# A change to a kernel

A Trainium2 kernel in raw Bass. Each change is traced through the code before it is run; then its result is given, and at the end why.

## The inputs

From the reference program:

~~~python
kernel_name = 'mk_gps_d2_gnn_r32_a1f4c3'
~~~

The reference program's inputs, by name, type and shape:

~~~text
x: float32 [3125, 256]
src: int32 [53125]
dst: int32 [53125]
L0_gnn_eps_down: float32 []
L0_gnn_W1_down: float32 [256, 64]
L0_gnn_lng_down: float32 [64]
L0_gnn_lnb_down: float32 [64]
L0_gnn_W2_down: float32 [64, 256]
L0_gnn_eps_up: float32 []
L0_gnn_W1_up: float32 [256, 64]
L0_gnn_lng_up: float32 [64]
L0_gnn_lnb_up: float32 [64]
L0_gnn_W2_up: float32 [64, 256]
L0_gnn_ln1_g: float32 [256]
L0_gnn_ln1_b: float32 [256]
L0_gnn_ln2_g: float32 [256]
L0_gnn_ln2_b: float32 [256]
L0_gnn_dir_emb: float32 [2, 256]
L0_mix_Wqkv: float32 [768, 256]
L0_mix_ln1_g: float32 [256]
L0_mix_ln1_b: float32 [256]
L0_mix_W1: float32 [256, 256]
L0_mix_b1: float32 [256]
L0_mix_W2: float32 [256, 256]
L0_mix_b2: float32 [256]
L0_mix_ln2_g: float32 [256]
L0_mix_ln2_b: float32 [256]
L0_ffn_gamma: float32 [256]
L0_ffn_beta: float32 [256]
L0_ffn_Wr: float32 [256, 8]
L0_ffn_br: float32 [8]
L0_ffn_W1: float32 [8, 256, 512]
L0_ffn_b1: float32 [8, 512]
L0_ffn_W2: float32 [8, 512, 256]
L0_ffn_b2: float32 [8, 256]
L1_gnn_W1: float32 [256, 256]
L1_gnn_b1: float32 [256]
L1_gnn_W2: float32 [256, 256]
L1_gnn_att_src: float32 [256]
L1_gnn_att_dst: float32 [256]
L1_gnn_b2: float32 [256]
L1_mix_Wq: float32 [256, 256]
L1_mix_Wkv: float32 [512, 256]
L1_mix_Wproj: float32 [256, 256]
L1_mix_bproj: float32 [256]
L1_ffn_gate_w: float32 [256, 16]
L1_ffn_gate_b: float32 [16]
L1_ffn_w1: float32 [16, 256, 512]
L1_ffn_w2: float32 [16, 256, 512]
L1_ffn_w3: float32 [16, 512, 256]
~~~

## The kernel

This version passes the check below. Parts that the changes do not touch are left out, as marked.

~~~python
from contextlib import ExitStack
import concourse.bass as bass
from concourse import mybir
F32 = mybir.dt.float32
F32R = mybir.dt.float32r
BF16 = mybir.dt.bfloat16
F16 = mybir.dt.float16
I32 = mybir.dt.int32
ALU = mybir.AluOpType
ACT = mybir.ActivationFunctionType
AX = mybir.AxisListType
NODES = 3125
# ... lines 13 to 15 left out
ROWS = 125
TILES = NODES // ROWS
GROUP = 5
# ... lines 19 to 34 left out
START = 4
# ... lines 36 to 57 left out
        for sem in self.sems[self.stage % 2][:count]:
# ... lines 59 to 64 left out
    def sb(self, name, shape, dt=F32):
        return self.stack.enter_context(self.nc.sbuf_tensor(f"{self.stage}_{name}", list(shape), dt))
    def ps(self, name, shape=(128, 512), dt=F32):
        return self.stack.enter_context(self.nc.psum_tensor(f"{self.stage}_{name}", list(shape), dt))
    def sem(self, name):
        assert name not in self.signals
        self.signals[name] = self.unused.pop(0)
        return self.signals[name]
# ... lines 73 to 76 left out
def layer_norm_stats(dve, nc, src, stats, mv, var_eps, n):
    for u in range(n):
        nc.vector.bn_stats(stats[:, u, :], src(u))
    dve.drain()
    for u in range(n):
        nc.vector.bn_aggr(mv[:, u, :], stats[:, u, :])
    dve.drain()
    return nc.vector.tensor_scalar(var_eps[:], mv[:, :, 1], LN_EPS, None, ALU.add)
def layer_norm_affine(dve, nc, src, out, mv, std, rstd, std_ready, value, gain, shift):
    for u in range(GROUP):
        nc.vector.scalar_tensor_tensor(out(u), src(u), mv[:, u, 0:1], gain, ALU.subtract, ALU.mult)
# ... lines 88 to 91 left out
        last = nc.vector.scalar_tensor_tensor(out(u), out(u), rstd[:, u:u + 1], shift, ALU.mult, ALU.add)
# ... lines 93 to 115 left out
        last = nc.scalar.activation(dst[:, k, 4 * ROWS:GROWS], banks[2][:, k * ROWS:(k + 1) * ROWS], fn, **more)
# ... lines 117 to 132 left out
    for step in early:
# ... lines 134 to 162 left out
def pair_rows(K, sp, g, sem):
    tiles = slice(g * GROUP, (g + 1) * GROUP)
    view = K.pair[0:2 * NODES].rearrange("(n t p) c -> n p t c", n=2, p=ROWS)
    rows_dma(sp, K.XN[:, tiles, :], view[0, :, tiles, :], sem)
    rows_dma(sp, K.Y[:, tiles, :], view[1, :, tiles, :], sem)
def front(nc, K, stage, w_y, y_width, w_kv, w_q, y_scale, x_from=None, x_landed=None, next_sems=0, edges=None):
    with ExitStack() as st:
# ... lines 170 to 173 left out
        stats, mv = m.sb("stats", (ROWS, GROUP, 6)), m.sb("mv", (ROWS, GROUP, 2))
# ... lines 175 to 235 left out
        def _(dve):
# ... lines 237 to 244 left out
            def statistics(g, b):
                if x_from is not None:
                    dve.wait_ge(x_in[b], (g - b) * 16 + 32 + START)
                elif isinstance(g, int):
                    dve.wait_ge(x_in[b], x_full + START)
                    for part in (K.XN, K.Y):
# ... lines 251 to 254 left out
                layer_norm_stats(dve, nc, lambda u: K.X[:, g * GROUP + u, :], stats, mv, var_eps,
                                 GROUP).then_inc(var_ready, 1)
            def normalise(g, b):
# ... lines 258 to 263 left out
                for u in range(GROUP):
                    last = nc.vector.tensor_scalar(xn[:, u, :], K.X[:, g * GROUP + u, :], mv[:, u, 0:1],
                                                   rstd[:, u:u + 1], ALU.subtract, ALU.mult)
                last.then_inc(xn_ready, 1)
            def group(g, b, then):
                for u in range(GROUP):
# ... lines 270 to 272 left out
                    if y_scale is None:
                        nc.vector.tensor_scalar(K.Y[:, t, 0:y_width], y, 0.0, None, ALU.add).then_inc(y_used, 1)
                    else:
                        nc.vector.tensor_scalar(K.Y[:, t, 0:y_width], y, y_scale[:, bass.ds(t, 1)], None,
# ... lines 277 to 299 left out
                if y_scale is None:
                    split3(dve, nc, K.Y[:, tiles, 0:y_width], y_rest[:],
                           [K.Yp[:, tiles, i * y_width:(i + 1) * y_width] for i in range(3)])
                else:
                    split2(dve, nc, K.Y[:, tiles, 0:y_width],
# ... lines 305 to 325 left out
        def _(pool):
# ... lines 327 to 330 left out
            def add(g, b):
# ... lines 332 to 335 left out
                nc.gpsimd.tensor_tensor(K.X[:, tiles, :], K.X[:, tiles, :], K.Y[:, tiles, :], ALU.add).then_inc(x_added, 1)
# ... lines 337 to 420 left out
class MixDown:
    def __init__(self, nc, stack, D):
        def sb(name, shape):
            return stack.enter_context(nc.sbuf_tensor("md_" + name, list(shape), F32))
# ... lines 425 to 430 left out
        self.eps1 = sb("eps1", (ROWS, 1))
# ... lines 432 to 434 left out
    def load(self, sp, sem):
# ... lines 436 to 445 left out
        sp.dma_start(self.eps1[:], D[gnn + "eps_down"].partition_broadcast(ROWS)).then_inc(sem, 16)
# ... lines 447 to 449 left out
def mix_and_down(nc, K, D):
    W, N = K.md, (TILES + 1) // 2
    WIDE = 2 * ROWS
    with ExitStack() as st:
# ... lines 454 to 459 left out
        hid = [m.sb(f"hid{i}", (ROWS, 2, 64)) for i in range(3)]
# ... lines 461 to 466 left out
        stats, mv = m.sb("stats", (ROWS, 2, 6)), m.sb("mv", (ROWS, 2, 2))
# ... lines 468 to 476 left out
        zh_done, hid_done, hid_t_done, w_done, base_done, row_done, zr_done, g_done, x1_done, xt_done, yy_done, y_done = (
            m.sem(n) for n in ("zh_done", "hid_done", "hid_t_done", "w_done", "base_done", "row_done", "zr_done",
# ... lines 479 to 484 left out
        def live(s):
            return 0 <= s < N
        def tiles(s):
            return 2 * s, min(2, TILES - 2 * s)
# ... lines 489 to 495 left out
        def _(dve):
            v = nc.vector
            v.tensor_scalar(W.eps1[:], W.eps1[:], 1.0, None, ALU.add)
            v.tensor_tensor(crow[:], W.flat[:, 0, :], W.flat[:, 1, :], ALU.add).then_inc(made, 1)
            v.memset(K.Yp[:, :, 192:256], 0.0)
            def moments(s, n, src, which):
                dve.drain()
                for u in range(n):
                    v.bn_stats(stats[:, u, :], src[:, u, :])
                dve.drain()
                for u in range(n):
                    v.bn_aggr(mv[:, u, :], stats[:, u, :])
                dve.drain()
                v.tensor_scalar(neg[which][:, s % 4, 0:n], mv[:, 0:n, 0], -1.0, None, ALU.mult)
                v.tensor_scalar(var[which][:, s % 4, 0:n], mv[:, 0:n, 1], LN_EPS, None,
                                ALU.add).then_inc(var_ready[which], 1)
            def shifts(s, which):
                n = tiles(s)[1]
                dve.wait_ge(rstd_ready[which], s + 1 + START)
                v.tensor_tensor(shift[which][:, s % 4, 0:n], neg[which][:, s % 4, 0:n], rstd[which][:, s % 4, 0:n],
                                ALU.mult).then_inc(shift_ready[which], 1)
# ... lines 517 to 544 left out
            def hidden(s):
                t, n = tiles(s)
                if s >= 3:
                    dve.wait_ge(zh_done, s - 2 + START)
                v.scalar_tensor_tensor(hid[s % 3][:, 0:n, :], K.Y[:, t:t + n, :], W.eps1[:], K.AGG[:, t:t + n, :],
                                       ALU.mult, ALU.add)
# ... lines 551 to 562 left out
            def split(s):
                t, n = tiles(s)
                dve.wait_ge(y_done, s + 1 + START)
                v.tensor_tensor(rest[s % 2][:, 0:n, :], K.Y[:, t:t + n, :], K.Yp[:, t:t + n, 0:64], ALU.subtract)
# ... lines 567 to 571 left out
            for s in range(-3, N + 6):
                if live(s + 3):
                    hidden(s + 3)
# ... lines 575 to 582 left out
                if live(s + 3):
                    moments(s + 3, tiles(s + 3)[1], hid[(s + 3) % 3], HID)
# ... lines 585 to 602 left out
        def _(act):
            def normalise(s, dst, src, which, done):
                act.wait_ge(shift_ready[which], s + 1 + START)
                for u in range(tiles(s)[1]):
                    last = nc.scalar.activation(dst[:, u, :], src[:, u, :], ACT.Identity,
                                                bias=shift[which][:, s % 4, u:u + 1],
                                                scale=rstd[which][:, s % 4, u:u + 1])
# ... lines 610 to 615 left out
            def turned(s, dst, bank, gain, ready, done):
                act.wait_ge(ready, s + 1 + START)
                wide = tiles(s)[1] * ROWS
                for k in range(KC):
                    last = nc.scalar.activation(dst[:, k, 0:wide], bank[:, k * WIDE:k * WIDE + wide], ACT.Identity,
                                                bias=W.tall[:, gain + 1, k:k + 1], scale=W.tall[:, gain, k:k + 1])
# ... lines 622 to 626 left out
            def gelu(s):
# ... lines 628 to 631 left out
                for h in range(KC):
                    last = nc.scalar.activation(ht[s % 2][:, h, 0:wide], ps_h[:, h * WIDE:h * WIDE + wide], ACT.Gelu,
                                                bias=W.b1[:, h:h + 1])
# ... lines 635 to 639 left out
            def hidden(s):
                if s >= 2:
                    act.wait_ge(hid_done, s - 1 + START)
                normalise(s, zh[s % 2], hid[s % 3], HID, zh_done)
            def hidden_turned(s):
                wide = tiles(s)[1] * ROWS
                act.wait_ge(hid_done, s + 1 + START)
                if s >= 2:
                    act.wait_ge(w_done, s - 1 + START)
                nc.scalar.activation(hid_t[s % 2][:, 0:wide], ps_s[0:64, 0:wide], ACT.Relu, bias=W.thin[:, 1:2],
                                     scale=W.thin[:, 0:1]).then_inc(hid_t_done, 1)
# ... lines 651 to 659 left out
            def narrow(s):
# ... lines 661 to 664 left out
                nc.scalar.activation(K.Y[:, t:t + n, :], y, ACT.Copy).then_inc(y_done, 1)
            for s in range(-3, N + 6):
                if live(s - 4):
                    rows_turned(s - 4)
                if live(s + 1):
                    hidden(s + 1)
# ... lines 671 to 685 left out
        def _(pool):
# ... lines 687 to 689 left out
            def wide(n, s):
                return W.wide[:, n, :].unsqueeze(1).broadcast_to([ROWS, tiles(s)[1], C])
            def root(s, which):
                n = tiles(s)[1]
                pool.wait_ge(var_ready[which], s + 1 + START)
                p.tensor_tensor(rstd[which][:, s % 4, 0:n], var[which][:, s % 4, 0:n], half[:, 0:n],
                                ALU.pow).then_inc(rstd_ready[which], 1)
# ... lines 697 to 742 left out
        def _(pe):
# ... lines 744 to 753 left out
            def turn(s, bank, src, ready, used, done):
# ... lines 755 to 757 left out
                for k in range(KC):
                    for u in range(tiles(s)[1]):
                        last = nc.tensor.transpose(bank[:, k * WIDE + u * ROWS:k * WIDE + (u + 1) * ROWS],
                                                   src[:, u, k * 128:(k + 1) * 128], K.ident_f[0:ROWS, 0:ROWS])
                last.then_inc(done, 1)
            def up(s):
# ... lines 764 to 767 left out
                for h in range(KC):
                    for k in range(KC):
                        last = nc.tensor.matmul(ps_h[:, h * WIDE:h * WIDE + wide], W.w1[:, k, h * 128:(h + 1) * 128],
                                                x1t[s % 2][:, k, 0:wide], start=(k == 0), stop=(k == KC - 1))
                last.then_inc(h_done, 1)
            def out(s):
# ... lines 774 to 776 left out
                for u in range(tiles(s)[1]):
                    bank = ps_o[0:ROWS, u * C:(u + 1) * C]
                    nc.tensor.matmul(bank, K.ones[0:1, 0:ROWS], crow[:], start=True, stop=False)
                    for k in range(KC):
                        last = nc.tensor.matmul(bank, ht[s % 2][:, k, u * ROWS:(u + 1) * ROWS], W.w2[:, k, :],
                                                start=False, stop=(k == KC - 1))
                last.then_inc(o_done, 1)
            def hidden(s):
                pe.wait_ge(zh_done, s + 1 + START)
                if s >= 1:
                    pe.wait_ge(hid_t_done, s + START)
                if s >= 6:
                    pe.wait_ge(y_done, s - 5 + START)
                for u in range(tiles(s)[1]):
                    last = nc.tensor.transpose(ps_s[0:64, u * ROWS:(u + 1) * ROWS], zh[s % 2][:, u, :],
                                               K.ident_f[0:ROWS, 0:ROWS])
                last.then_inc(hid_done, 1)
            def rows(s):
# ... lines 795 to 797 left out
                for u in range(tiles(s)[1]):
                    last = nc.tensor.matmul(ps_w[0:ROWS, u * C:(u + 1) * C], hid_t[s % 2][:, u * ROWS:(u + 1) * ROWS],
                                            W.wg[:], start=True, stop=True)
                last.then_inc(w_done, 1)
            def narrow(s):
# ... lines 803 to 806 left out
                for u in range(tiles(s)[1]):
                    for k in range(KC):
                        last = nc.tensor.matmul(ps_s[0:ROWS, 256 + u * 64:256 + (u + 1) * 64],
                                                xt[s % 2][:, k, u * ROWS:(u + 1) * ROWS], W.wy[:, k, :],
# ... lines 811 to 813 left out
            for s in range(-3, N + 6):
# ... lines 815 to 828 left out
                if live(s + 2):
                    hidden(s + 2)
class Edges:
    def __init__(self, nc, stack, banks):
        def sb(name, shape, dt=F32):
            return stack.enter_context(nc.sbuf_tensor("edges_" + name, list(shape), dt))
# ... lines 835 to 938 left out
def build_adjacency(nc, K, D):
    with ExitStack() as st:
        m = Memory(nc, st, "adj", K.banks)
        E = K.edges
# ... lines 943 to 997 left out
        def _(pool):
            K.banks.arm(pool, MIX_SEMS)
            def sums(t, b, i):
# ... lines 1001 to 1005 left out
                nc.gpsimd.tensor_tensor(K.AGG[:, t, :], two_parts[b][:], parts[b][:, 128:192], ALU.add)
# ... lines 1007 to 1168 left out
class GinUp:
    LOADS = 9
    def __init__(self, nc, stack, D):
        def sb(name, shape):
            return stack.enter_context(nc.sbuf_tensor("gu_" + name, list(shape), F32))
        self.D = D
        self.w2, self.eps1 = sb("w2", (64, C)), sb("eps1", (ROWS, 1))
        self.thin, self.wide = sb("thin", (64, 2)), sb("wide", (ROWS, 2, C))
        self.extra = sb("extra", (ROWS, 3, C))
    def load(self, sp, sem):
# ... lines 1179 to 1183 left out
        sp.dma_start(self.eps1[:], D[g + "eps_up"].partition_broadcast(ROWS)).then_inc(sem, 16)
        for n, name in enumerate(("lng_up", "lnb_up")):
            sp.dma_start(self.thin[:, n:n + 1], D[g + name + "_cols"]).then_inc(sem, 16)
        sp.dma_start(self.wide[:, 0, :], D[g + "ln2_g"].partition_broadcast(ROWS)).then_inc(sem, 16)
        sp.dma_start(self.wide[:, 1, :], D[g + "ln2_b"].partition_broadcast(ROWS)).then_inc(sem, 16)
def gin_up(nc, K):
    cuts = [(a, min(a + 500, NODES)) for a in range(0, NODES, 500)]
    W = K.gu
    with ExitStack() as st:
        m = Memory(nc, st, "up", K.banks)
        adj_t = K.adj_in + [K.QT[0:ROWS, i // 2, :].bitcast(BF16)[:, (i % 2) * NODES:(i % 2 + 1) * NODES] for i in range(4)]
        agg_t = m.sb("agg_t", (128, NODES))
        ps = [m.ps(f"ps{i}") for i in range(7)]
        arrived = [m.sem(f"in{i}") for i in range(8)]
        used, summed, moved, turned, w_in = (m.sem(n) for n in ("used", "summed", "moved", "turned", "w_in"))
        block = m.block()
        @block.gpsimd
        def _(pool):
            K.banks.arm(pool, SETTLE_SEMS)
        @block.sync
        def _(sp):
            def load(t):
                rows_dma(sp, adj_t[t % 8], K.adj_t[t:t + 1].rearrange("t p n -> (t p) n"), arrived[t % 8])
            for t in range(4, 8):
                load(t)
            W.load(sp, w_in)
            for t in range(8, TILES):
                sp.wait_ge(used, t - 7 + START)
                load(t)
            for c in range(8):
                sp.wait_ge(arrived[c], ((TILES + 7 - c) // 8 - (c < 4)) * 32 + START)
            sp.wait_ge(w_in, W.LOADS * 16 + START)
        @block.tensor
        def _(pe):
            def tile(t):
                pe.wait_ge(arrived[t % 8], (t // 8 + (t % 8 >= 4)) * 32 + START)
                for half in range(2):
                    for n, (a, z) in enumerate(cuts):
                        last = nc.tensor.matmul(ps[n][:, 0:z - a], K.Yp[:, t, half * 128:half * 128 + 128],
                                                adj_t[t % 8][:, a:z], start=(t == 0 and half == 0),
                                                stop=(t == TILES - 1 and half == 1))
                        if t == TILES - 1 and half == 1:
                            last.then_inc(summed, 1)
                if t < TILES - 1:
                    last.then_inc(used, 1)
            for t in range(TILES):
                tile(t)
            for t in range(TILES):
                pe.wait_ge(moved, ((t + 1) * ROWS + 499) // 500 + START)
                last = nc.tensor.transpose(ps[t // 4][0:ROWS, (t % 4) * 128:(t % 4) * 128 + 128],
                                           agg_t[:, t * ROWS:(t + 1) * ROWS], K.ident_f[:])
                if t % 4 == 3 or t == TILES - 1:
                    last.then_inc(turned, 1)
        @block.scalar
        def _(act):
            for i, (a, z) in enumerate(cuts):
                act.wait_ge(summed, i + 1 + START)
                nc.scalar.activation(agg_t[:, a:z], ps[i][:, 0:z - a], ACT.Copy).then_inc(moved, 1)
        @block.vector
        def _(dve):
            v = nc.vector
            dve.wait_ge(w_in, W.LOADS * 16 + START)
            v.tensor_scalar(W.eps1[:], W.eps1[:], 1.0, None, ALU.add)
# ... lines 1247 to 1252 stand in the diff
                    v.tensor_tensor(dst[:, tiles, :], dst[:, tiles, :],
                                    W.extra[:, n, :].unsqueeze(1).broadcast_to([ROWS, GROUP, C]), ALU.add)
            for i in range(7):
                n = min(4, TILES - 4 * i)
                dve.wait_ge(turned, i + 1 + START)
                v.tensor_reduce(K.AGG[:, 4 * i:4 * i + n, :],
                                ps[i][0:ROWS, 0:n * 128].rearrange("p (t i f) -> p t f i", i=2, f=64),
                                AX.X, ALU.add)
class Experts:
    def __init__(self, layer):
        self.layer = layer
        self.n = 8 if layer == 0 else 16
        self.slot_tiles = (2 * NODES + self.n * 127) // 128
        assert self.slot_tiles % 8 == 0
        self.hidden = 512
        self.ring = 8
        self.parts = 4 if layer == 0 else 3
        self.up_width = KC * self.hidden + (self.hidden // 128 if layer == 0 else 0)
        self.down_width = self.hidden // 128 * C + (C if layer == 0 else 0)
    def keep(self, stack, sb):
        self.ups = [sb(stack, f"up{self.layer}_{i}", (128, self.ring, self.up_width)) for i in range(1 + self.layer)]
        self.downs = sb(stack, f"down{self.layer}", (128, self.ring, self.down_width))
    def load(self, sp, D, e, place, sem):
        names = ("L0_ffn_W1",) if self.layer == 0 else ("L1_ffn_w1", "L1_ffn_w2")
        wide = KC * self.hidden
        for ups, name in zip(self.ups, names):
            sp.dma_start(ups[:, place, 0:wide].rearrange("p (k h) -> p k h", k=KC),
                         D[name][e].rearrange("(k p) h -> p k h", p=128)).then_inc(sem, 16)
        tall = self.hidden // 128 * C
        sp.dma_start(self.downs[:, place, 0:tall].rearrange("p (k h) -> p k h", h=C),
                     D["L0_ffn_W2" if self.layer == 0 else "L1_ffn_w3"][e].rearrange("(k p) h -> p k h", p=128)).then_inc(sem, 16)
        if self.layer == 0:
            sp.dma_start(self.ups[0][:, place, wide:], D["L0_ffn_b1"][e]).then_inc(sem, 16)
            sp.dma_start(self.downs[:, place, tall:], D["L0_ffn_b2"][e].partition_broadcast(128)).then_inc(sem, 16)
class Slots:
    def __init__(self, nc, m, K, X, banks, hots):
        self.nc, self.K, self.X = nc, K, X
        E, S = X.n, X.slot_tiles
        self.pick = m.sb("pick", (ROWS, TILES, 2, E))
        self.gate = m.sb("gate", (ROWS, TILES, 2))
        self.both = m.sb("both", (ROWS, TILES, E))
        self.below = m.sb("below", (ROWS, ROWS))
        self.keep, self.total, self.run = (m.sb(n, (ROWS, E, TILES)) for n in ("keep", "total", "run"))
        self.base, self.base_i = m.sb("base", (ROWS, 4, E)), m.sb("base_i", (ROWS, E), I32)
        self.place, self.picked = m.sb("place", (ROWS, TILES, E)), m.sb("picked", (ROWS, TILES, 2, E))
        self.slot_f, self.slot = m.sb("slot_f", (ROWS, TILES, 2)), m.sb("slot", (ROWS, TILES * 2), I32)
        self.tile_no = m.sb("tile_no", (ROWS, S))
        self.passed, self.owner = m.sb("passed", (1, S, E)), m.sb("owner", (1, S))
        self.turn = m.sb("turn", (1, 3, S))
        self.part_i, self.part = m.sb("part_i", (ROWS, 2, TILES * 2), I32), m.sb("part", (ROWS, 2, TILES * 2))
        self.node = m.sb("node", (ROWS, TILES, 2))
        self.spare = m.sb("spare", (128, 1))
        self.place_f = m.sb("place_f", (128, 4, S))
        self.hot, self.low_hot, self.high_hot = hots
        self.ps_p, self.ps_s, self.ps_r = banks
        self.picks_ready, self.counted, self.made, self.filled, self.hot_ready, self.hot_used, self.rows_found = (
            m.sem(n) for n in ("picks_ready", "counted", "made", "filled", "hot_ready", "hot_used", "rows_found"))
    def number(self, pool):
        nc, X, L0 = self.nc, self.X, self.X.layer == 0
        nc.gpsimd.memset(self.below[:], 1.0).then_inc(self.filled, 1)
        pool.wait_ge(self.filled, 1 + START)
        nc.gpsimd.affine_select(out=self.below[:], in_=self.below[:], compare_op=ALU.is_gt, fill=0.0,
                                base=0, pattern=[[1, ROWS]], channel_multiplier=-1)
# ... lines 1316 to 1321 left out
    def count(self, pe):
        nc, K, X = self.nc, self.K, self.X
        E, S = X.n, X.slot_tiles
# ... lines 1325 to 1340 left out
        nc, K, X, L0 = self.nc, self.K, self.X, self.X.layer == 0
# ... lines 1342 to 1394 left out
            v.tensor_copy(K.place[:, 0:X.slot_tiles], turn[:, 2, :])
        for n in range(2):
            v.tensor_tensor(picked[:, :, n, :], pick[:, :, n, :], place[:], ALU.mult)
        dve.drain()
        v.tensor_reduce(slot_f[:], picked[:], AX.X, ALU.add)
        dve.drain()
        v.tensor_copy(slot[:], slot_f[:].rearrange("p t n -> p (t n)"))
        dve.drain()
        v.tensor_scalar(part_i[:, 0, :], slot[:], 7, None, ALU.arith_shift_right)
        v.tensor_scalar(part_i[:, 1, :], slot[:], 127, None, ALU.bitwise_and)
        dve.drain()
        v.tensor_copy(part[:], part_i[:])
        dve.drain()
        wide_low, wide_high = [ROWS, GROUP * 2, 128], [ROWS, GROUP * 2, X.slot_tiles]
        def hots(g, b, i):
            at = bass.ds(g * (GROUP * 2), GROUP * 2)
            tiles = bass.ds(g * GROUP, GROUP)
            v.tensor_tensor(hot[:], K.number_f[0:ROWS, 0:X.slot_tiles].unsqueeze(1).broadcast_to(wide_high),
                            part[:, 0, at].unsqueeze(2).broadcast_to(wide_high), ALU.is_equal)
            if not isinstance(g, int) or g >= 2:
                dve.wait_ge(self.hot_used, g - 1 + START)
            v.tensor_tensor(low_hot[b][:], K.number_f[0:ROWS, :].unsqueeze(1).broadcast_to(wide_low),
                            part[:, 1, at].unsqueeze(2).broadcast_to(wide_low), ALU.is_equal)
            dve.drain()
            for n, what in enumerate((node, gate)):
                last = v.tensor_tensor(high_hot[b][:, :, n, :], hot[:],
                                       what[:, tiles, :].rearrange("p t n -> p (t n)").unsqueeze(2).broadcast_to(wide_high),
                                       ALU.mult)
            last.then_inc(self.hot_ready, 1)
            dve.drain()
        hots(0, 0, 0)
        hots(1, 1, 0)
        with dve.Fori(1, GROUPS // 2) as i:
            hots(i * 2, 0, i)
            hots(i * 2 + 1, 1, i)
        hots(GROUPS - 1, 0, GROUPS // 2)
        dve.wait_ge(self.rows_found, 1 + START)
        at, empty, to, from_ = (place_f[:, i, :] for i in range(4))
        found = ps_r[:, 0:2 * X.slot_tiles].rearrange("p (n s) -> p n s", n=2)
        v.tensor_scalar(at, found[:, 0, :], -1.0, 0.0, ALU.add, ALU.max)
        v.tensor_scalar(empty, found[:, 0, :], 0.0, spare[:], ALU.is_equal, ALU.mult)
        if L0:
            v.tensor_scalar(from_, found[:, 0, :], float(NODES + 1), -float(NODES), ALU.is_ge, ALU.mult)
        v.tensor_copy(K.slot_gate[:, 0:X.slot_tiles], found[:, 1, :])
        dve.drain()
        v.tensor_tensor(to, at, empty, ALU.add)
        if L0:
            v.tensor_tensor(from_, from_, at, ALU.add)
        dve.drain()
        v.tensor_copy(K.slot_src[:, 0:X.slot_tiles], from_ if L0 else at)
        v.tensor_copy(K.slot_dst[:, 0:X.slot_tiles], to)
def hot_buffers(m, X):
    S = X.slot_tiles
    return (m.sb("hot", (ROWS, GROUP * 2, S)), [m.sb(f"low_hot{i}", (ROWS, GROUP * 2, 128)) for i in range(2)],
            [m.sb(f"high_hot{i}", (ROWS, GROUP * 2, 2, S)) for i in range(2)])
def settle(nc, K, D, X):
    W, E, N = K.gu, X.n, (TILES + 1) // 2
    WIDE = 2 * ROWS
    with ExitStack() as st:
        m = Memory(nc, st, "settle", K.banks)
        wr, bias = m.sb("wr", (128, KC, E)), m.sb("bias", (ROWS, E))
        hid, row, zr, z = ([m.sb(f"{n}{i}", (ROWS, 2, w)) for i in range(3)]
                           for n, w in (("hid", 64), ("row", C), ("zr", C), ("z", C)))
        zh = [m.sb(f"zh{i}", (ROWS, 2, 64)) for i in range(2)]
        hid_t = [m.sb(f"hid_t{i}", (64, WIDE)) for i in range(2)]
        xt = [m.sb(f"xt{i}", (128, KC, WIDE)) for i in range(2)]
        stats = m.sb("stats", (ROWS, 2, 6))
        mv = m.sb("mv", (ROWS, 4, 3, 2, 2))
        std, rstd, shift = (m.sb(n, (ROWS, 4, 3, 2)) for n in ("std", "rstd", "shift"))
        guards = m.sb("guards", (ROWS, 2))
        logit = m.sb("logit", (ROWS, TILES, E))
        top, top_at = m.sb("top", (ROWS, TILES, 8)), m.sb("top_at", (ROWS, TILES, 8), mybir.dt.uint32)
        at_f = m.sb("at_f", (ROWS, TILES, 8))
        gap, grown, denom = (m.sb(n, (ROWS, TILES)) for n in ("gap", "grown", "denom"))
        ps_h = m.ps("ps_h")
        ps_w, ps_t = ([m.ps(f"{n}{i}") for i in range(2)] for n in ("ps_w", "ps_t"))
        counts, found = m.ps("counts"), m.ps("found")
        ps_l = [m.ps("ps_l"), found]
        room = K.XN[:].rearrange("p t c -> p (t c)")
        H, S = GROUP * 2, X.slot_tiles
        def part_of_room(at, width):
            return room[:, at:at + H * width].rearrange("p (n w) -> p n w", n=H)
        lows = [part_of_room(i * H * 128, 128) for i in range(2)]
        highs = [part_of_room(2 * H * 128 + i * H * 2 * S, 2 * S).rearrange("p n (k s) -> p n k s", k=2)
                 for i in range(2)]
        hot = part_of_room(2 * H * 128 + 2 * H * 2 * S, S)
        slots = Slots(nc, m, K, X, (counts[:, 0:TILES * E], counts[:, TILES * E:2 * TILES * E], found),
                      (hot, lows, highs))
        w_in, weights_in, cols_in = (m.sem(n) for n in ("w_in", "weights_in", "cols_in"))
        stored = [m.sem(f"stored{i}") for i in range(3)]
        zh_done, turned, hid_t_done, w_done, w_used, zr_done, scaled, added, z_done, t_done, xt_done, l_done, l_used = (
            m.sem(n) for n in ("zh_done", "turned", "hid_t_done", "w_done", "w_used", "zr_done", "scaled", "added",
# ... lines 1487 to 1492 stand in the diff
        def live(s):
            return 0 <= s < N
        def tiles(s):
            return 2 * s, min(2, TILES - 2 * s)
        @block.sync
        def _(sp):
            sp.dma_start(wr[:], D["L0_ffn_Wr"].rearrange("(k p) o -> p k o", p=128)).then_inc(w_in, 16)
            sp.dma_start(bias[:], D["L0_ffn_br"].partition_broadcast(ROWS)).then_inc(w_in, 16)
            for n, name in enumerate(("gamma", "beta")):
                sp.dma_start(K.ffn_cols[:, n, :], D[f"L0_ffn_{name}_cols"]).then_inc(cols_in, 16)
            for e in range(X.ring):
                X.load(sp, D, e, e, weights_in)
            for s in range(N):
                t, n = tiles(s)
                sp.wait_ge(z_done, s + 1 + START)
                rows_dma(sp, K.rows_dram[t:t + n].rearrange("t p c -> p t c"), z[s % 3][:, 0:n, :], stored[s % 3])
            sp.wait_ge(w_in, 32 + START)
            sp.wait_ge(cols_in, 32 + START)
            sp.wait_ge(weights_in, X.ring * X.parts * 16 + START)
            for i in range(3):
                sp.wait_ge(stored[i], (N + 2 - i) // 3 * 32 + START)
        @block.vector
        def _(dve):
            v = nc.vector
            def moments(s, step, src, which):
                n = tiles(s)[1]
                for u in range(n):
                    v.bn_stats(stats[:, u, :], src(u))
                dve.drain()
                for u in range(n):
# ... lines 1523 to 1534 stand in the diff
                if s >= 3:
                    dve.wait_ge(zr_done, s - 2 + START)
                dve.wait_ge(w_done, s + 1 + START)
                v.tensor_tensor(row[s % 3][:, 0:n, :], ps_w[s % 2][0:ROWS, 0:n * C].rearrange("p (u c) -> p u c", c=C),
                                K.X1[:, t:t + n, :], ALU.add).then_inc(w_used, 1)
                dve.drain()
                v.tensor_scalar(row[s % 3][:, 0:n, :], row[s % 3][:, 0:n, :], 0.0, None, ALU.max)
                dve.drain()
                return moments(s, step, lambda u: row[s % 3][:, u, :], ROW)
            def sums(s, step):
                t = tiles(s)[0]
                dve.wait_ge(added, s + 1 + START)
                dve.drain()
                return moments(s, step, lambda u: K.X[:, t + u, :], OUT)
            def choose(s):
                t, n = tiles(s)
                dve.wait_ge(l_done, s + 1 + START)
                v.tensor_tensor(logit[:, t:t + n, :], ps_l[s % 2][0:ROWS, 0:n * E].rearrange("p (u e) -> p u e", e=E),
                                bias[:].unsqueeze(1).broadcast_to([ROWS, n, E]), ALU.add).then_inc(l_used, 1)
                dve.drain()
                for u in range(t, t + n):
                    v.max(top[:, u, :], logit[:, u, :])
                dve.drain()
                for u in range(t, t + n):
                    v.max_index(top_at[:, u, :], top[:, u, :], logit[:, u, :])
            def shifts(step):
                at = step % 4
                if live(step - 4):
                    dve.wait_ge(zh_done, step - 3 + START)
                if live(step - 7):
                    dve.wait_ge(zr_done, step - 6 + START)
                if live(step - 10):
                    dve.wait_ge(z_done, step - 9 + START)
                dve.wait_ge(std_ready, step + 1 + START)
                v.reciprocal(rstd[:, at], std[:, at])
                dve.drain()
                v.scalar_tensor_tensor(shift[:, at], mv[:, at, :, :, 0], -1.0, rstd[:, at], ALU.mult,
                                       ALU.mult).then_inc(shift_ready, 1)
            v.memset(mv[:], 0.0)
            dve.drain()
            dve.wait_ge(w_in, 32 + START)
            for s in range(N + 10):
                if live(s):
                    last = hidden(s, s)
                if live(s - 9):
                    choose(s - 9)
                if 1 <= s <= STEPS:
                    shifts(s - 1)
                if live(s - 3):
                    last = rows(s - 3, s)
                if live(s - 6):
                    last = sums(s - 6, s)
                if s < STEPS:
                    last.then_inc(mv_ready, 1)
            dve.drain()
            v.tensor_tensor(gap[:], top[:, :, 1], top[:, :, 0], ALU.subtract).then_inc(gap_ready, 1)
            v.tensor_copy(at_f[:], top_at[:])
            dve.drain()
            for n in range(2):
                v.tensor_tensor(slots.pick[:, :, n, :], K.number_f[0:ROWS, 0:E].unsqueeze(1).broadcast_to([ROWS, TILES, E]),
                                at_f[:, :, n:n + 1].broadcast_to([ROWS, TILES, E]), ALU.is_equal)
            dve.wait_ge(grown_ready, 1 + START)
            v.tensor_scalar(denom[:], grown[:], 1.0, None, ALU.add)
# ... lines 1598 to 1604 left out
        def _(act):
            def normalise(s, step, dst, src, which, done):
                act.wait_ge(shift_ready, step + START)
                for u in range(tiles(s)[1]):
                    last = nc.scalar.activation(dst[:, u, :], src(u), ACT.Identity,
                                                bias=shift[:, (step - 1) % 4, which, u:u + 1],
                                                scale=rstd[:, (step - 1) % 4, which, u:u + 1])
                last.then_inc(done, 1)
            def hidden_turned(s):
                wide = tiles(s)[1] * ROWS
                act.wait_ge(turned, s + 1 + START)
                if s >= 2:
                    act.wait_ge(w_done, s - 1 + START)
                nc.scalar.activation(hid_t[s % 2][:, 0:wide], ps_h[0:64, 0:wide], ACT.Relu, bias=W.thin[:, 1:2],
                                     scale=W.thin[:, 0:1]).then_inc(hid_t_done, 1)
            def turned_rows(s):
                wide = tiles(s)[1] * ROWS
                act.wait_ge(t_done, s + 1 + START)
                if s >= 2:
                    act.wait_ge(l_done, s - 1 + START)
                for k in range(KC):
                    last = nc.scalar.activation(xt[s % 2][:, k, 0:wide], ps_t[s % 2][:, k * WIDE:k * WIDE + wide],
                                                ACT.Identity, bias=K.ffn_cols[:, 1, k:k + 1],
                                                scale=K.ffn_cols[:, 0, k:k + 1])
                last.then_inc(xt_done, 1)
            def hidden(s, step):
                if s >= 2:
                    act.wait_ge(turned, s - 1 + START)
                normalise(s, step, zh[s % 2], lambda u: hid[s % 3][:, u, :], HID, zh_done)
            def rows(s, step):
                if s >= 3:
                    act.wait_ge(added, s - 2 + START)
                normalise(s, step, zr[s % 3], lambda u: row[s % 3][:, u, :], ROW, zr_done)
            def out(s, step):
                if s >= 3:
                    act.wait_ge(t_done, s - 2 + START)
                    act.wait_ge(stored[s % 3], s // 3 * 32 + START)
                t = tiles(s)[0]
                normalise(s, step, z[s % 3], lambda u: K.X[:, t + u, :], OUT, z_done)
            def roots(step):
                at = step % 4
                act.wait_ge(mv_ready, step + 1 + START)
                nc.scalar.activation(std[:, at, OUT, :], mv[:, at, OUT, :, 1], ACT.Sqrt, bias=guards[:, 1:2],
                                     scale=1.0 + LN_EPS)
                nc.scalar.activation(std[:, at, HID:OUT, :], mv[:, at, HID:OUT, :, 1], ACT.Sqrt,
                                     bias=guards[:, 0:1]).then_inc(std_ready, 1)
            act.wait_ge(cols_in, 32 + START)
            act.wait_ge(guards_made, 1 + START)
            for s in range(N + 9):
                if 1 <= s <= STEPS:
                    roots(s - 1)
                if s == STEPS + 1:
                    nc.scalar.activation(grown[:, 0:1], guards[:, 0:1], ACT.Exp)
                if live(s - 2):
                    hidden_turned(s - 2)
                if live(s - 8):
                    turned_rows(s - 8)
                if live(s - 1):
                    hidden(s - 1, s)
                if live(s - 4):
                    rows(s - 4, s)
                if live(s - 7):
                    out(s - 7, s)
            act.wait_ge(gap_ready, 1 + START)
            nc.scalar.activation(grown[:], gap[:], ACT.Exp).then_inc(grown_ready, 1)
        @block.gpsimd
        def _(pool):
# ... lines 1672 to 1677 stand in the diff
                p.tensor_tensor(zr[s % 3][:, 0:n, :], zr[s % 3][:, 0:n, :],
                                W.wide[:, 0, :].unsqueeze(1).broadcast_to([ROWS, n, C]), ALU.mult).then_inc(scaled, 1)
            def add(s):
# ... lines 1681 to 1687 stand in the diff
                if s == 8:
                    slots.number(pool)
                    K.banks.arm(pool, EXPERTS_SEMS)
        @block.tensor
        def _(pe):
            def turn(s):
                pe.wait_ge(zh_done, s + 1 + START)
                if s >= 1:
                    pe.wait_ge(hid_t_done, s + START)
                for u in range(tiles(s)[1]):
                    last = nc.tensor.transpose(ps_h[0:64, u * ROWS:(u + 1) * ROWS], zh[s % 2][:, u, :],
                                               K.ident_f[0:ROWS, 0:ROWS])
                last.then_inc(turned, 1)
            def rows(s):
                t, n = tiles(s)
                pe.wait_ge(hid_t_done, s + 1 + START)
                if s >= 2:
                    pe.wait_ge(w_used, s - 1 + START)
                for u in range(n):
                    last = nc.tensor.matmul(ps_w[s % 2][0:ROWS, u * C:(u + 1) * C],
                                            hid_t[s % 2][:, u * ROWS:(u + 1) * ROWS], W.w2[:], start=True, stop=True)
                last.then_inc(w_done, 1)
            def turn_rows(s):
                pe.wait_ge(z_done, s + 1 + START)
                if s >= 2:
                    pe.wait_ge(xt_done, s - 1 + START)
                for k in range(KC):
                    for u in range(tiles(s)[1]):
                        last = nc.tensor.transpose(ps_t[s % 2][:, k * WIDE + u * ROWS:k * WIDE + (u + 1) * ROWS],
                                                   z[s % 3][:, u, k * 128:(k + 1) * 128], K.ident_f[0:ROWS, 0:ROWS])
                last.then_inc(t_done, 1)
            def logits(s):
                n = tiles(s)[1]
                pe.wait_ge(xt_done, s + 1 + START)
                if s >= 2:
                    pe.wait_ge(l_used, s - 1 + START)
                for u in range(n):
                    for k in range(KC):
                        last = nc.tensor.matmul(ps_l[s % 2][0:ROWS, u * E:(u + 1) * E],
                                                xt[s % 2][:, k, u * ROWS:(u + 1) * ROWS], wr[:, k, :],
                                                start=(k == 0), stop=(k == KC - 1))
                last.then_inc(l_done, 1)
            pe.wait_ge(w_in, 32 + START)
            for s in range(N + 9):
                if live(s - 2):
                    rows(s - 2)
                if live(s - 8):
                    logits(s - 8)
                if live(s - 1):
                    turn(s - 1)
                if live(s - 7):
                    turn_rows(s - 7)
            slots.count(pe)
def route(nc, K, D, X, sums):
    E = X.n
    with ExitStack() as st:
        m = Memory(nc, st, "route1", K.banks)
        wr = m.sb("wr", (128, KC, E))
        bias = m.sb("bias", (ROWS, E))
        stats, mv = m.sb("stats", (ROWS, GROUP, 6)), m.sb("mv", (ROWS, GROUP, 2))
        var_eps, std, rstd = (m.sb(n, (ROWS, GROUP)) for n in ("var_eps", "std", "rstd"))
        row = [m.sb(f"row{i}", (ROWS, GROUP, C)) for i in range(2)]
        xt = [m.sb(f"xt{i}", (128, KC, GROWS)) for i in range(2)]
# ... lines 1751 to 1792 left out
        def _(dve):
            v = nc.vector
            def prepare(g):
                layer_norm_stats(dve, nc, lambda u: K.X[:, g * GROUP + u, :], stats, mv, var_eps,
# ... lines 1797 to 1803 left out
                for u in range(GROUP):
                    last = v.tensor_scalar(row[g % 2][:, u, :], K.X[:, g * GROUP + u, :], mv[:, u, 0:1],
# ... lines 1806 to 1892 left out
def experts(nc, K, D, X, sums, next_sems, landed_x=None):
    L0, H = X.layer == 0, X.hidden
    HB = H // 128
    with ExitStack() as st:
# ... lines 1897 to 1902 left out
        hid = [m.sb(f"hid{i}", (128, HB * 128)) for i in range(2)]
# ... lines 1904 to 1966 left out
        def _(pe):
# ... lines 1968 to 1984 left out
            def down(t, r):
# ... lines 1986 to 1990 left out
                for h in range(HB):
                    last = nc.tensor.matmul(ps_o[b][:, 0:C], hid[b][:, h * 128:(h + 1) * 128],
# ... lines 1993 to 2006 left out
        def _(act):
# ... lines 2008 to 2012 left out
            def activate(t, r):
                b = r % 2
                act.wait_ge(h_done, t + 1 + START)
                if L0:
                    if not isinstance(t, int) or t >= 2:
                        act.wait_ge(o_done, t - 1 + START)
                    for h in range(HB):
                        last = nc.scalar.activation(hid[b][:, h * 128:(h + 1) * 128], ps_h[b][0][:, h * 128:(h + 1) * 128],
# ... lines 2021 to 2050 left out
        def _(dve):
# ... lines 2052 to 2064 left out
            def product(t, r):
                b = r % 2
                if not L0:
# ... lines 2068 to 2070 left out
                    nc.vector.tensor_tensor(hid[b][:], gate[b][:], ps_h[b][1][:], ALU.mult).then_inc(hid_ready, 1)
# ... lines 2072 to 2108 left out
def middle(nc, K, D):
    half = 13
    PIECES = 5
    with ExitStack() as st:
# ... lines 2113 to 2133 left out
        def live(t):
            return 0 <= t < TILES
# ... lines 2136 to 2269 left out
        def _(dve):
# ... lines 2271 to 2302 left out
            for i in range(TILES + 2):
                n, y = i - 1, i - 2
                if live(n):
                    dve.wait_ge(summed, n + 1 + START)
                    v.tensor_tensor(acc[:], ps_g[n % 2][0:ROWS, 0:C], K.Y[:, n, :], ALU.add)
# ... lines 2308 to 2310 left out
                if live(y):
                    dve.wait_ge(y_done, y + 1 + START)
                    v.tensor_scalar(K.Y[:, y, :], ps_y[0:ROWS, 0:C], 0.0, None, ALU.add)
# ... lines 2314 to 2331 left out
def gat(nc, K, D):
    quads = [(a, min(a + 4, TILES)) for a in range(0, TILES, 4)]
    NQ = len(quads)
    with ExitStack() as st:
# ... lines 2336 to 2479 left out
        def _(pe):
            def tile(t, b, i):
# ... lines 2482 to 2489 left out
                for n, (a, z) in enumerate(quads):
                    pe.wait_ge(t_read, t * NQ + n + 1 + START)
                    for s in range(a, z):
                        last = nc.tensor.matmul(ps_o[b][0:ROWS, 0:C], prob_t[:, s * ROWS:(s + 1) * ROWS],
                                                K.Y[:, s, :], start=(s == 0), stop=(s == TILES - 1))
# ... lines 2495 to 2498 left out
def program(nc, D, result):
    X0, X1 = Experts(0), Experts(1)
    slots = 128 * max(X0.slot_tiles, X1.slot_tiles)
    K = Kept()
    K.D = D
    K.adj = nc.dram_tensor("adjacency", (TILES, ROWS, TILES * ROWS), BF16).ap()
    K.adj_t = nc.dram_tensor("adjacency_t", (TILES, ROWS, NODES), BF16).ap()
    K.rows_dram = nc.dram_tensor("expert_rows", (TILES, ROWS, C), F32).ap()
    K.pair = nc.dram_tensor("pair", (2 * NODES + 128, C), F32).ap()
    K.banks = Banks(nc)
    for n, X in enumerate((X0, X1)):
        X.rows_in, X.scattered = K.banks.zero[12 * n:12 * n + 8], K.banks.zero[12 * n + 8:12 * n + 12]
    with ExitStack() as all_:
        def sb(stack, name, shape, dt=F32):
            return stack.enter_context(nc.sbuf_tensor(name, list(shape), dt))
        K.X = sb(all_, "X", (ROWS, TILES, C))
        K.ident_f, K.ident_b = sb(all_, "ident_f", (128, 128)), sb(all_, "ident_b", (128, 128), BF16)
        K.number_row, K.number_f = sb(all_, "number_row", (128, 128), F16), sb(all_, "number_f", (128, 128))
        K.zeros, K.ones = sb(all_, "zeros", (1, 512)), sb(all_, "ones", (128, 128))
        K.DEG, K.DINV, K.AT_DST = (sb(all_, n, (ROWS, TILES)) for n in ("DEG", "DINV", "AT_DST"))
        K.slot_gate = sb(all_, "slot_gate", (128, slots // 128))
        K.slot_src, K.slot_dst = (sb(all_, n, (128, slots // 128), I32) for n in ("slot_src", "slot_dst"))
        K.place, K.loads, K.ends = (sb(all_, n, (1, 64), I32) for n in ("place", "loads", "ends"))
        K.kv = sb(all_, "kv", (128, KC, KVW))
        constants(nc, K)
        K.ffn_cols = sb(all_, "ffn_cols", (128, 2, KC))
        with ExitStack() as layer:
            K.XN, K.Y = sb(layer, "XN", (ROWS, TILES, C)), sb(layer, "Y", (ROWS, TILES, C))
            whole = K.Y
            with ExitStack() as first:
                K.Y, K.AGG = whole[:, :, 0:64], whole[:, :, 64:128]
# ... lines 2530 to 2546 left out
                K.Y = whole
# ... lines 2548 to 2563 left out
def lay_out(inputs):
# ... lines 2565 to 2582 left out
    src, dst = a.pop("src"), a.pop("dst")
    for name, e in (("src", src), ("dst", dst)):
# ... lines 2585 to 2603 left out
~~~

## The check

Each version is built for the chip and then run in the instruction-level simulator with its race detector on. The run must end, and the outputs must be finite and agree with the reference within bounds. A version can fail by a data race, a semaphore race, a deadlock, NaN or inf, wrong values, a read of memory that it has not written, or a refusal by the build. The simulator fills memory that was never written with NaN and refuses most reads of bytes that still belong to an earlier tile.

## Change 1, to the kernel above

~~~diff
--- before.py
+++ after.py
@@ -1247,6 +1247,7 @@
             v.tensor_tensor(W.extra[:, 0, :], W.extra[:, 0, :], W.extra[:, 1, :], ALU.add)
             v.tensor_tensor(W.extra[:, 2, :], W.extra[:, 2, :], W.wide[:, 1, :], ALU.add)
             dve.drain()
+            v.tensor_scalar(K.Y, K.Y, W.eps1[:], None, ALU.mult)
             for g in range(GROUPS):
                 tiles = slice(g * GROUP, (g + 1) * GROUP)
                 for dst, n in ((K.X1, 0), (K.X, 2)):
@@ -1487,6 +1488,7 @@
                                "z_done", "t_done", "xt_done", "l_done", "l_used"))
         gap_ready, grown_ready, guards_made = m.sem("gap_ready"), m.sem("grown_ready"), m.sem("guards_made")
         mv_ready, std_ready, shift_ready = (m.sem(n) for n in ("mv_ready", "std_ready", "shift_ready"))
+        hid_done = m.sem("hid_done")
         block = m.block()
         HID, ROW, OUT = range(3)
         STEPS = N + 6
@@ -1523,12 +1525,7 @@
                     last = v.bn_aggr(mv[:, step % 4, which, u, :], stats[:, u, :])
                 return last
             def hidden(s, step):
-                t, n = tiles(s)
-                if s >= 3:
-                    dve.wait_ge(zh_done, s - 2 + START)
-                v.scalar_tensor_tensor(hid[s % 3][:, 0:n, :], K.Y[:, t:t + n, 0:64], W.eps1[:], K.AGG[:, t:t + n, :],
-                                       ALU.mult, ALU.add)
-                dve.drain()
+                dve.wait_ge(hid_done, s + 1 + START)
                 return moments(s, step, lambda u: hid[s % 3][:, u, :], HID)
             def rows(s, step):
                 t, n = tiles(s)
@@ -1672,6 +1669,12 @@
             p = nc.gpsimd
             p.memset(guards[:, 0:1], LN_EPS)
             p.memset(guards[:, 1:2], LN_EPS * LN_EPS).then_inc(guards_made, 1)
+            def hidden(s):
+                t, n = tiles(s)
+                if s >= 3:
+                    pool.wait_ge(zh_done, s - 2 + START)
+                p.tensor_tensor(hid[s % 3][:, 0:n, :], K.Y[:, t:t + n, 0:64], K.AGG[:, t:t + n, :],
+                                ALU.add).then_inc(hid_done, 1)
             def gain(s):
                 n = tiles(s)[1]
                 pool.wait_ge(zr_done, s + 1 + START)
@@ -1681,7 +1684,10 @@
                 t, n = tiles(s)
                 pool.wait_ge(scaled, s + 1 + START)
                 p.tensor_tensor(K.X[:, t:t + n, :], K.X[:, t:t + n, :], zr[s % 3][:, 0:n, :], ALU.add).then_inc(added, 1)
+            hidden(0)
             for s in range(N + 9):
+                if live(s + 1):
+                    hidden(s + 1)
                 if live(s - 5):
                     gain(s - 5)
                     add(s - 5)
~~~

### Trace

1. Hunks in order.
   - Hunk 1 (`gin_up`, vector): adds `v.tensor_scalar(K.Y, K.Y, W.eps1[:], None, ALU.mult)` after a drain. Touches K.Y and eps1.
   - Hunk 2 (`settle`): adds semaphore `hid_done`.
   - Hunk 3 (vector `hidden`): removes the wait on `zh_done`, the `scalar_tensor_tensor` into `hid[s % 3]` and a `dve.drain()`; adds a wait on `hid_done`.
   - Hunk 4 (gpsimd): adds `hidden(s)`, which writes `hid[s % 3]` from K.Y and K.AGG and increments `hid_done`.
   - Hunk 5 (gpsimd loop): calls `hidden(0)` first, then `hidden(s + 1)` at the head of each trip.

2. Hunk 1, ordering. `W.eps1` gets +1.0 on the same engine, and `dve.drain()` stands before the new line, so the scalar read is ordered. The load of eps1 is covered by `dve.wait_ge(w_in, W.LOADS * 16 + START)`. The tensor engine in `gin_up` reads `K.Yp`, not K.Y. The following lines write K.X1, K.X and K.AGG. With `K.Y, K.AGG = whole[:, :, 0:64], whole[:, :, 64:128]`, AGG lies in other columns. No printed engine in this block touches K.Y, so the access is ordered.

3. Hunk 1, operand. Is `K.Y` without `[:]` an access pattern here? Inside `first` it is a slice of `whole`, hence one. `K.Y = whole` comes later at the same indentation, and the call of `gin_up` is among the lines left out. If the call comes before it, the operand is [125, 25, 64] fp32 with a [125, 1] scalar, legal on the vector engine, written exactly in place. That point cannot be settled from the printed lines.

4. Arithmetic. The old form was Y·(1+eps) + AGG. The new form scales Y once in `gin_up`, then adds AGG on gpsimd. K.Y in `settle` is read only at the moved line, so no printed reader sees a scaled value by mistake. The values agree.

5. Hunk 2, count of semaphores. `gin_up` runs `K.banks.arm(pool, SETTLE_SEMS)`, and waits in `settle` add START = 4. The names used before the change are 7 in Slots, 3 loads, 3 `stored`, 13 in the long list, 3 and 3: 32. `hid_done` is the 33rd. If SETTLE_SEMS were 32, no armed semaphore would be left for `hid_done`. The constant's value and the body of `arm` are left out; this is a risk, not a finding.

6. Hunk 4, engine and memory. `p.tensor_tensor` has two SBUF inputs and an SBUF output, all fp32, on 125 partitions; no PSUM operand. K.AGG was written by the vector engine in the preceding block, K.Y likewise by then, and each gpsimd core uses its own partitions. Legal.

7. The `hid` ring. Can gpsimd overwrite `hid[0]` at s = 3 while it is still read? `pool.wait_ge(zh_done, s - 2 + START)` wants 1 + START, which is ACT's normalise of s = 0. That normalise waited on `shift_ready`, which follows the vector engine's `bn_stats` of hid 0 through `mv_ready` and `std_ready`. Both readers are covered. At s = 12 the wait is 10, hid(9), same slot 0. Closed.

8. Deadlock by order. Gpsimd trip s issues hidden(s+1), which needs zh_done s - 1, that is ACT hidden(s-2) in ACT trip s - 1. That trip needs shifts(s-2) in vector trip s - 1, which needs hid_done for s - 1, made in gpsimd trip s - 2. It also needs sums(s-7), whose add is gpsimd trip s - 2. Every edge goes to an earlier trip. Trip 0: hidden(0), hidden(1) without a wait. Trip 5: hidden(6) waits for zh_done 4, from ACT trip 4. The last is hidden(12) in trip 11, waiting for zh_done 10. `slots.number` at s = 8 stands between hidden(9) and hidden(10), and its printed wait is on its own `filled`. No cycle, given armed semaphores.

9. Hunk 3, the removed drain. It did order the write of `hid` before `bn_stats`; that duty passes to `hid_done`. Did it order anything else? `stats` is a single buffer, (ROWS, 2, 6), shared by all three callers of `moments`. Each call does `v.bn_stats(stats[:, u, :], src(u))`, a drain, then `v.bn_aggr(mv[...], stats[:, u, :])`, with no drain after it.

10. Trips 0 and 1 by hand, vector engine. Trip 0: hidden(0) writes stats[:, 0] and stats[:, 1], drains, bn_aggr reads both, and the last one increments `mv_ready`. choose, shifts, rows and sums are not live. Trip 1: hidden(1) waits `hid_done` ≥ 2 + START, then `bn_stats` writes stats[:, 0]. Between the `bn_aggr` that reads stats and the `bn_stats` that overwrites it there is now only that wait. Before the change a drain stood there.

11. Does the wait order them? hidden(1) on gpsimd has no wait on the vector engine at all (s < 3), so hid_done can reach 2 + START early. In a middle trip, 8: hidden(8) on gpsimd waited for zh_done 6, that is ACT hidden(5), far behind the `bn_aggr` of sums(1) in vector trip 7. The wait never covers the last `bn_aggr`. The increment of `mv_ready` is not waited on by this engine here.

12. Do the other callers keep their drain? `rows` drains twice before `moments`. `sums` has `dve.wait_ge(added, ...)`, then `dve.drain()`, then `moments` over K.X, which gpsimd wrote and the wait already covers; the stats reuse is a duty left for that drain. `hots` also ends in a drain before the next call rewrites `hot`. So hidden alone now rewrites a same-engine buffer with its last reader undrained.

13. Is issue order enough for a write after a read? The Trainium skill, VectorE page, says the pipe flush after an operation is a gap between starts and not a data-visibility fence, and that an operation not held starts earlier. The measured case there is a read after a write; for this overwrite it promises no order. A detector that counts an instruction finished only at a drain or semaphore reports `stats` as unordered, on every schedule, from trip 1.

14. Weighing. The ring, the trip order, the arithmetic and the operands close. Two unseen points remain: the armed count and the width of K.Y at the call. The printed fault is the overwrite of `stats` by `bn_stats` in hidden(1) against `bn_aggr` of hidden(0), left without the drain. The forecast is a data race on `stats`; what could spare it is a detector that accepts same-engine overwrite after read in queue order.

Verdict before the run: it fails with a data race (chance of passing: 27 in 100).

### Result

The version failed with a data race.

~~~text
RaceCondition: Single-core race (core 0)
WRITE(settle_stats) without proper synchronization with prior op READ(settle_stats) which is DVE instruction #1640, but this WRITE is only synchronized with DVE instructions through #1639.
Prior Instruction I-6333 : DVE BNStatsAggregate out=[dt.float32@settle_mv_set:[[48, 125], [1, 2]]] in=[dt.float32@settle_stats_set:[[12, 125], [1, 6]]] 
Current Instruction I-6336 : DVE BNStats wait:S[signal232]>=6 out=[dt.float32@settle_stats_set:[[12, 125], [1, 6]]] in=[dt.float32@settle_hid1_set:[[128, 125], [1, 64]]] 
~~~

## Trying a fix

Steps 10 and 12 found this. The message's WRITE is hidden(1)'s BNStats (I-6336, reading hid1, wait ≥6); its READ is hidden(0)'s BNStatsAggregate (I-6333, DVE #1640), synchronised only through #1639. A drain in hidden must follow that read; rows and sums already drain.

~~~diff
--- before.py
+++ after.py
@@ -1527,4 +1527,5 @@
             def hidden(s, step):
                 dve.wait_ge(hid_done, s + 1 + START)
+                dve.drain()
                 return moments(s, step, lambda u: hid[s % 3][:, u, :], HID)
             def rows(s, step):
~~~

The drain completes the previous bn_aggr reads of stats before hidden's bn_stats overwrites them, in every trip, and all three callers of moments then drain first. It adds no semaphore, no space and no edge between engines. The race was reported in settle, so gin_up had already run. What remains is a later race on the gpsimd side or a left-out reader of the scaled K.Y; the traced hid ring and trip order speak against the former. Chance of passing: 90 in 100.

The patched version passed the check.

In the message it is the WRITE that is synchronised only through #1639, one short of the READ at #1640. The passing run confirms that one drain in the vector `hidden` ends the reported race; no run tested the `K.Y` scaling alone, and the patched version was not run on a chip. The patch cures the fault and keeps the move to gpsimd. A drain at the head of `moments` would serve too.

## Why change 1 failed

The rule, from the message, is that the race detector does not take queue order alone on the vector engine as ordering a write after a read. Before the change the drain in `hidden`, put there for `hid`, also protected `stats`. Whether a chip is harmed is unclear: the case that the Trainium skill, VectorE page, gives as measured is a stale read after a write, and the case here is a write after a read.

The trace in hindsight. The forecast was right. Steps 9 to 13 decided it.

Step 8 is false in "It also needs sums(s-7)": `shifts(s - 2)` needs `mv_ready` of step s - 2, whose trip includes `sums(s - 8)`, with its add in gpsimd trip s - 3; in vector trip s - 1 `shifts` precedes `sums`. Its "Every edge goes to an earlier trip" is also too strong: ACT `hidden(s - 2)` and the vector engine's `shifts(s - 2)` both stand in trip s - 1, where the order is ACT `roots(s - 2)`, then `shifts(s - 2)`, then ACT `hidden(s - 2)`. The absence of a cycle stands.

Steps 3 and 5 rested on left-out lines. The pass of the patched version shows that `hid_done` had its offset, that `K.Y` was accepted as an operand, and that the scaled values agree within bounds.

To carry over. When a producer moves to another engine and its drain goes with it, check which other buffers that drain ordered, here the single `stats` scratch reused by the next call. A wait on the new producer covers only that producer's own work and what the producer itself waited for.
